# A change to a kernel

A Trainium2 kernel in raw Bass. Each change is traced through the code before it is run; then its result is given, and at the end why.

## The inputs

From the reference program:

~~~python
kernel_name = 'mk_early_fusion_d2_tok_img768_r4_9e3809'
~~~

The reference program's inputs, by name, type and shape:

~~~text
x: float32 [8, 3, 64, 64]
txt: float32 [8, 128, 192]
L0_tok_W0: float32 [64, 48]
L0_tok_b0: float32 [64]
L0_tok_W1: float32 [64, 192]
L0_tok_b1: float32 [64]
L0_tok_W2: float32 [64, 768]
L0_tok_b2: float32 [64]
L0_tok_Wf: float32 [192, 192]
L0_tok_bf: float32 [192]
L0_tok_idx0: int32 [4096]
L0_tok_idx1: int32 [1024]
L0_tok_idx2: int32 [256]
L0_attn_w_qkv: float32 [192, 576]
L0_attn_w_proj: float32 [192, 192]
L0_attn_b_proj: float32 [192]
L0_ffn_gate_w: float32 [192, 8]
L0_ffn_gate_b: float32 [8]
L0_ffn_w1: float32 [8, 192, 768]
L0_ffn_b1: float32 [8, 768]
L0_ffn_w2: float32 [8, 768, 192]
L0_ffn_b2: float32 [8, 192]
L1_attn_ln_in_g: float32 [192]
L1_attn_ln_in_b: float32 [192]
L1_attn_Wk: float32 [768, 192]
L1_attn_Wv: float32 [768, 192]
L1_attn_Wq: float32 [768, 192]
L1_attn_km_w1: float32 [48, 192]
L1_attn_km_b1: float32 [48]
L1_attn_km_w2: float32 [768, 48]
L1_attn_km_b2: float32 [768]
L1_attn_vm_w1: float32 [48, 192]
L1_attn_vm_b1: float32 [48]
L1_attn_vm_w2: float32 [768, 48]
L1_attn_vm_b2: float32 [768]
L1_attn_qm_w1: float32 [48, 192]
L1_attn_qm_b1: float32 [48]
L1_attn_qm_w2: float32 [768, 48]
L1_attn_qm_b2: float32 [768]
L1_attn_lnk_g: float32 [64]
L1_attn_lnk_b: float32 [64]
L1_attn_lnv_g: float32 [64]
L1_attn_lnv_b: float32 [64]
L1_attn_lnq_g: float32 [64]
L1_attn_lnq_b: float32 [64]
L1_attn_Wo: float32 [192, 768]
L1_attn_lr_scale: float32 [12]
L1_attn_Wg: float32 [192, 192]
L1_attn_bg: float32 [192]
L1_ffn_router_w: float32 [192, 8]
L1_ffn_router_b: float32 [8]
L1_ffn_w1: float32 [8, 192, 512]
L1_ffn_w2: float32 [8, 192, 512]
L1_ffn_w3: float32 [8, 512, 192]
~~~

## The kernel

This version passes the check below. Parts that the changes do not touch are left out, as marked.

~~~python
from contextlib import ExitStack
import numpy as np
import concourse.bass as bass
from concourse import mybir
F32 = mybir.dt.float32
BF16 = mybir.dt.bfloat16
I32 = mybir.dt.int32
ACT = mybir.ActivationFunctionType
ALU = mybir.AluOpType
AX = mybir.AxisListType
P = 128
B = 8
C = 192
KT = 96
NT = 3
G = B * NT
NTOK = NT * P
EPS = 1e-5
E = 8
NH0, DH0 = 8, 24
SCALE = DH0 ** -0.5
# ... lines 22 to 24 left out
H, HD = 12, 64
# ... lines 26 to 37 left out
def after(n):
    return n + 1
# ... lines 40 to 106 left out
def tile_of(t, g):
    return t[:, g, :] if type(g) is int else t[:, ds(g, 1), :].rearrange("p a b -> p (a b)")
def column_of(t, g):
    return t[:, g:g + 1] if type(g) is int else t[:, ds(g, 1)]
def stepped(eng, tiles, step):
    step(0, 0, 0)
    step(1, 0, 1)
    with eng.Fori(1, tiles // 2 - 1) as i:
# ... lines 115 to 120 left out
def tokenizer(k):
    nc, d = k.nc, k.d
    with ExitStack() as ctx:
# ... lines 124 to 127 left out
        g0 = sb("g0", [P, 2, 16, 3 * B])
        g1 = sb("g1", [64, 16, 12 * B])
        g2 = sb("g2", [16, 16, 48 * B])
# ... lines 131 to 156 left out
        s_cut, s_tr, s_trs, s_lv, s_lvs, s_up, s_y, s_h, s_hs, s_z, s_st = (
            k.sem("t_" + n) for n in ("cut", "tr", "trs", "lv", "lvs", "up", "y", "h", "hs", "z", "st"))
# ... lines 159 to 166 left out
                            (up1, "up1"), (up2, "up2")):
                sp.dma_start(t[:], d[name]).then_inc(s_w, 16)
            sp.dma_start(bf[:], d["bf"].broadcast_to([P, C])).then_inc(s_w, 16)
            sp.dma_start(k.h[:, :, :].rearrange("p (b t) c -> p b t c", t=NT)[:, :, 2, :],
                         d["txt"].rearrange("b p c -> p b c")).then_inc(s_w, 16)
            sp.wait_ge(s_z, after(1))
            for n in range(0, N0, 8):
                sp.dma_start(k.xs[n * P:(n + 8) * P, :].rearrange("(n p) c -> p n c", p=P),
                             zero[:, :].rearrange("p (a c) -> p a c", a=1).broadcast_to([P, 8, C])).then_inc(k.s_consts, 16)
            sp.wait_ge(s_w, after(16 * 9))
        @block.gpsimd
        def _(pool):
            nc.gpsimd.memset(k.ident[:], 0.0).then_inc(s_id, 1)
            nc.gpsimd.memset(k.half[:], -0.5)
            nc.gpsimd.memset(k.half2[:], 0.5)
            nc.gpsimd.memset(k.ones[:], 1.0).then_inc(s_id, 1)
            pool.wait_ge(s_id, after(2))
            nc.gpsimd.affine_select(out=k.ident[:], in_=k.ident[:], compare_op=ALU.not_equal, fill=1.0, base=0,
                                    pattern=[[-1, P]], channel_multiplier=1).then_inc(s_id, 1)
            pool.wait_ge(s_ix, after(48))
            for j in range(16):
                for t in range(2):
                    nc.gpsimd.indirect_dma_start(g0[:, t, j, :], None, d["x0r"],
                                                 bass.IndirectOffsetOnAxis(ap=ix0[:, t, j:j + 1], axis=0)).then_inc(s_g, 16)
                nc.gpsimd.indirect_dma_start(g1[:, j, :], None, d["x1r"],
                                             bass.IndirectOffsetOnAxis(ap=ix1[:, j:j + 1], axis=0)).then_inc(s_g, 16)
                nc.gpsimd.indirect_dma_start(g2[:, j, :], None, d["x2r"],
                                             bass.IndirectOffsetOnAxis(ap=ix2[:, j:j + 1], axis=0)).then_inc(s_g, 16)
        @block.vector
        def _(dve):
            nc.vector.memset(zero[:], 0.0).then_inc(s_z, 1)
            nc.vector.memset(c0[:], 0.0).then_inc(s_c0, 1)
# ... lines 199 to 210 stand in the diff
                                            ALU.add).then_inc(s_hs, 1)
# ... lines 212 to 223 stand in the diff
                for i in range(2):
                    nc.tensor.transpose(pT1[0:KT, i * 64:(i + 1) * 64],
                                        c1[:, i * 8:(i + 1) * 8, :].rearrange("p j c -> p (j c)"), k.ident[0:64, 0:64])
                flat2 = c2[:, :, :].rearrange("p j c -> p (j c)")
                for i in range(6):
# ... lines 229 to 234 stand in the diff
                for i in range(6):
                    nc.tensor.matmul(pO[0:16, 64:128], t2T[:, i, :], w2T[:, i, :], start=i == 0, stop=i == 5)
                for i in range(2):
                    nc.tensor.matmul(pO[0:64, 0:64], t1T[:, i, :], w1T[:, i, :], start=i == 0, stop=i == 1)
                for t in range(2):
                    last = nc.tensor.matmul(pY[0:64, t, 0:P], w0T[64 * t:64 * t + 48, :], t0T[64 * t:64 * t + 48, :],
                                            start=True, stop=True)
                last.then_inc(s_lv, 1)
# ... lines 243 to 248 stand in the diff
                    for i in range(3):
# ... lines 250 to 264 stand in the diff
                nc.scalar.activation(o2[:], pO[0:16, 64:128], ACT.Copy).then_inc(s_lvs, 1)
                act.wait_ge(s_h, after(b))
                for t in range(2):
                    nc.scalar.activation(yT[:, 0, t * P:(t + 1) * P], pY[0:64, t, 0:P], ACT.Identity,
                                         bias=lb[:, 0:1]).then_inc(s_y, 1)
                act.wait_ge(s_up, after(b + 1))
                for i in (1, 2):
                    nc.scalar.activation(yT[:, i, :], pU[0:64, (i - 1) * 256:i * 256], ACT.Identity,
# ... lines 273 to 278 stand in the diff
    with ExitStack() as ctx:
        sb = lambda n, s, dt=F32: k.sb(n, s, dt, ctx)
        wq = sb("wq", [KT, 2, 2, P])
        wk = sb("wk", [KT, 2, 2, P])
        wv = sb("wv", [KT, 2, C])
        wp = sb("wp", [P, 2, C])
        dsel = sb("dsel", [P, P])
        xn = sb("xn", [P, NT, C])
        xnT = sb("xnT", [KT, 2, NTOK])
        qT = sb("qT", [P, 2, NTOK])
        kz = sb("kz", [P, 2, 4, NTOK])
        va = sb("va", [P, NT, NH0, 32])
        mx = sb("mx", [P, NU])
        pm = sb("pm", [P, 2, 4, NTOK])
        pT = sb("pT", [P, NT, NH0, NTOK])
        oR = sb("oR", [P, 2, NTOK])
        rec = sb("rec", [P, 2, NTOK])
        oN = sb("oN", [P, 2, NTOK])
        S = k.ps("aS", [P, 4, 512], ctx)
        Gp = k.ps("aG", [P, 4, 512], ctx)
        names = ("w", "st", "lk", "var", "root", "pre", "xn", "xt", "xts", "q", "k", "v", "qs", "ks", "vs", "sc", "mx", "ex",
# ... lines 300 to 305 stand in the diff
            order = [(m, t) for m in range(6) for t in range(NT) if (t == 1 or (t == 2 and m % 2)) == on_act]
            return on_act, order.index((n, kt)), len(order)
        @block.sync
        def _(sp):
            k.start_at_one(sp)
            for t, n in ((wq, "wq"), (wk, "wk"), (wv, "wv"), (wp, "wp"), (dsel, "dsel")):
                sp.dma_start(t[:], d[n]).then_inc(s_w, 16)
            sp.wait_ge(s_w, after(80))
        @block.gpsimd
        def _(pool):
            nc.gpsimd.memset(kz[:], 0.0).then_inc(s_pre, 1)
            nc.gpsimd.memset(va[:], 1.0).then_inc(s_pre, 1)
            root_step(k, pool, s_var, s_root)
            pool.wait_ge(s_pre, after(2))
        @block.vector
        def _(dve):
# ... lines 322 to 334 stand in the diff
                dve.wait_ge(s_k, after(b + 1))
# ... lines 336 to 343 stand in the diff
                        dve.wait_ge(s_sc, after(b * NU + u + 1))
                        v.tensor_reduce(mx[:, u:u + 1], S[:, j, 0:NTOK], AX.X, ALU.max, negate=True).then_inc(s_mx, 1)
                def keys(n):
                    for kt in range(NT):
                        if not evacuator(n, kt)[0]:
                            dve.wait_ge(s_pt, after(b * 18 + n * NT + kt + 1))
                            v.tensor_copy(pT[:, kt, 4 * (n % 2):4 * (n % 2) + 4, (n // 2) * P:(n // 2 + 1) * P],
                                          Gp[:, kt, :].rearrange("p (h t) -> p h t", t=P)).then_inc(s_pd, 1)
                maxima(0)
                for n in range(1, 6):
# ... lines 354 to 380 stand in the diff
                last.then_inc(s_xt, 1)
                pe.wait_ge(s_xts, after(2 * b + 2))
                pe.wait_ge(s_or, after(2 * b))
                for g in range(2):
                    for i in range(2):
                        last = mm(Gp[:, 2 + g, 0:NTOK], wq[:, i, g, :], xnT[:, i, :], start=i == 0, stop=i == 1)
                last.then_inc(s_q, 1)
                for g in range(2):
# ... lines 389 to 402 stand in the diff
                        if n:
                            pe.wait_ge(s_ex, after(b * NU + u - 3))
                        mm(S[:, j, 0:NTOK], qT[:, n % 2, (n // 2) * P:(n // 2 + 1) * P], kz[:, n % 2, j, :],
                           start=True, stop=True).then_inc(s_sc, 1)
                def turn(n):
                    pe.wait_ge(s_ex, after(b * NU + 4 * n + 4))
                    for kt in range(NT):
                        if n:
                            on_act, at, of = evacuator(n - 1, kt)
                            pe.wait_ge(s_pa if on_act else s_pd, after(b * of + at + 1))
                        for j in range(4):
                            last = nc.tensor.transpose(Gp[:, kt, j * P:(j + 1) * P], pm[:, n % 2, j, kt * P:(kt + 1) * P], k.ident[:])
                        last.then_inc(s_pt, 1)
                scores(0)
                for n in range(1, 6):
                    scores(n)
                    turn(n - 1)
                turn(5)
                pe.wait_ge(s_pa, after(b * 9 + 9))
                pe.wait_ge(s_pd, after(b * 9 + 9))
                for g in range(2):
                    for j in range(4):
                        for kt in range(NT):
                            last = mm(Gp[32 * j:32 * j + 32, 2 + g, 0:NTOK], va[:, kt, 4 * g + j, :], pT[:, kt, 4 * g + j, :],
                                      start=kt == 0, stop=kt == NT - 1)
# ... lines 428 to 450 stand in the diff
                    for j in range(4):
                        u = 4 * n + j
                        act.wait_ge(s_mx, after(b * NU + u + 1))
                        A(pm[:, n % 2, j, :], S[:, j, 0:NTOK], ACT.Exp, bias=mx[:, u:u + 1]).then_inc(s_ex, 1)
                def keys(n):
                    for kt in range(NT):
                        if evacuator(n, kt)[0]:
                            act.wait_ge(s_pt, after(b * 18 + n * NT + kt + 1))
                            A(pT[:, kt, 4 * (n % 2):4 * (n % 2) + 4, (n // 2) * P:(n // 2 + 1) * P],
                              Gp[:, kt, :].rearrange("p (h t) -> p h t", t=P), ACT.Copy).then_inc(s_pa, 1)
                exps(0)
                for n in range(1, 6):
                    exps(n)
                    keys(n - 1)
                keys(5)
# ... lines 466 to 471 stand in the diff
    with ExitStack() as ctx:
        sb = lambda n, s, dt=F32: k.sb(tag + n, s, dt, ctx)
        w = sb("w", [KT, 2, E])
        bias = sb("bias", [P, E])
        tri = sb("tri", [P, P])
        rank8 = sb("rank8", [P, E])
        seg = sb("seg", [P, E, NC * G])
        starts = sb("starts", [1, ntiles])
        xb = sb("xb", [P, 2, 4, C])
        xT = sb("xT", [KT, 2, 2, 4 * P])
        lg = sb("lg", [P, G, E])
        pr = sb("pr", [P, G, E])
        key = sb("key", [P, G, E])
        oh = sb("oh", [P, E, NC, G])
        m1 = sb("m1", [P, 3, G])
        tot = sb("tot", [P, E, NC, G])
        inc = sb("inc", [P, E, NC, G])
        ne = sb("ne", [P, 3, E])
        nei = sb("nei", [P, E], I32)
        ends = sb("ends", [P, E])
        posf = sb("posf", [P, NC, G])
        cmp = sb("cmp", [1, ntiles, E])
        eidf = sb("eidf", [1, ntiles])
        xo = sb("xo", [P, G, C])
        pX = k.ps(tag + "pX", [P, 2, 2, 512], ctx)
        pL = k.ps(tag + "pL", [P, 2, 512], ctx)
        rounds = G // 4
        pC = k.ps(tag + "pC", [P, 512], ctx)
        pS = k.ps(tag + "pS", [P, 512], ctx)
        s_w, s_c, s_lk, s_xb, s_xo, s_xt, s_xts, s_l, s_ls, s_d, s_oh, s_cnt, s_pos = (
            k.sem(tag + n) for n in ("w", "c", "lk", "xb", "xo", "xt", "xts", "l", "ls", "d", "oh", "cnt", "pos"))
# ... lines 503 to 533 left out
        def _(dve):
# ... lines 535 to 538 left out
            def norm(i, s):
                if not known(i) or i > 1:
                    dve.wait_ge(s_xt, after(i - 1))
                for x_, s_ in ((xb, s_xb), (xo, s_xo)):
                    for t in range(4):
                        g = i * 4 + t
                        v.tensor_scalar(xb[:, s, t, :] if x_ is xb else tile_of(xo, g), tile_of(k.h, g),
                                        column_of(k.mean, g), column_of(k.rstd, g), ALU.subtract, ALU.mult).then_inc(s_, 1)
            def step(i, uses, s):
                if not (known(i) and i >= rounds - 2):
                    norm(i + 2, s)
                dve.wait_ge(s_l, after(i + 1))
                four = lg[:, i * 4:i * 4 + 4, :] if known(i) else lg[:, ds(i * 4, 4), :]
                v.tensor_copy(four, pL[:, s, 0:4 * E].rearrange("p (t e) -> p t e", e=E)).then_inc(s_ls, 1)
            norm(0, 0)
            norm(1, 1)
# ... lines 555 to 563 left out
            link(v.reciprocal(m1[:, 2, :], m1[:, 1, :]))
# ... lines 565 to 575 left out
            if NC == 2:
                link(v.tensor_tensor(m1[:, 0, :], k.wtop[:, 0, :], k.wtop[:, 1, :], ALU.add))
                link(v.reciprocal(m1[:, 1, :], m1[:, 0, :]))
# ... lines 579 to 608 left out
        def _(pe):
            pe.wait_ge(s_w, after(80))
            def turn(i, s):
                pe.wait_ge(s_xb, after(i * 4 + 4))
                if not known(i) or i > 1:
                    pe.wait_ge(s_xts, after(i - 1))
                for t in range(4):
                    for c in range(2):
                        last = nc.tensor.transpose(pX[0:KT, s, c, t * P:(t + 1) * P], xb[:, s, t, c * KT:(c + 1) * KT], k.ident[:])
                last.then_inc(s_xt, 1)
            def step(i, uses, s):
                pe.wait_ge(s_xts, after(i + 1))
                if not known(i) or i > 1:
                    pe.wait_ge(s_ls, after(i - 1))
                for t in range(4):
                    for c in range(2):
                        last = nc.tensor.matmul(pL[:, s, t * E:(t + 1) * E], xT[:, s, c, t * P:(t + 1) * P], w[:, c, :],
                                                start=c == 0, stop=c == 1)
                last.then_inc(s_l, 1)
                if not (known(i) and i >= rounds - 2):
                    turn(i + 2, s)
            turn(0, 0)
            turn(1, 1)
# ... lines 632 to 638 left out
        def _(act):
            def turned(i, s):
                act.wait_ge(s_xt, after(i + 1))
                nc.scalar.activation(xT[:, s, :, :], pX[0:KT, s, :, :], ACT.Copy).then_inc(s_xts, 1)
            def step(i, uses, s):
                act.wait_ge(s_l, after(i + 1))
                if not (known(i) and i >= rounds - 2):
                    turned(i + 2, s)
            turned(0, 0)
            turned(1, 1)
# ... lines 649 to 652 left out
def load_rows(sp, x, src, s_x, s_used, tiles):
# ... lines 654 to 657 left out
    with sp.Fori(0, tiles // 2 - 1) as i:
# ... lines 659 to 676 left out
def experts0(k):
# ... lines 678 to 680 left out
    with ExitStack() as ctx:
# ... lines 682 to 692 left out
        s_on, s_xt, s_xts, s_h, s_hs, s_ht, s_hts, s_y, s_ys = (
# ... lines 694 to 704 left out
        def _(pe):
# ... lines 706 to 722 left out
            def step(n, uses, s):
                e = expert(n)
                pe.wait_ge(s_xts, after(n + 1))
                if not known(n) or n > 1:
                    pe.wait_ge(s_hs, after(n - 1))
                for c in range(2):
                    for f in range(2):
                        last = nc.tensor.matmul(pH[:, s, f, 0:HF], xT[0:KT + c, s, c, :],
                                                w1[0:KT + c, c, ds(e, 1), f * HF:(f + 1) * HF].rearrange("p a f -> p (a f)"),
                                                start=c == 0, stop=c == 1)
                last.then_inc(s_h, 1)
                if not (known(n) and n == N0 - 1):
                    rows(n + 1, uses + s, 1 - s)
                if not (known(n) and n == 0):
                    output(n - 1, 1 - s)
                pe.wait_ge(s_hs, after(n + 1))
                for m in range(NM):
                    last = nc.tensor.transpose(pT[:, m // 3, (m % 3) * P:(m % 3 + 1) * P],
                                               hb[:, s, m // 3, (m % 3) * P:(m % 3 + 1) * P], k.ident[:])
                last.then_inc(s_ht, 1)
# ... lines 743 to 746 left out
        def _(act):
            act.preload_act_table(ACT.Gelu)
            def step(n, uses, s):
                act.wait_ge(s_h, after(n + 1))
                if not known(n) or n > 1:
                    act.wait_ge(s_ht, after(n - 1))
                nc.scalar.activation(hb[:, s, :, :], pH[:, s, :, 0:HF], ACT.Gelu).then_inc(s_hs, 1)
                if not (known(n) and n == 0):
                    store(n - 1, 1 - s)
# ... lines 756 to 774 left out
            def step(n, uses, s):
                if not (known(n) and n == N0 - 1):
                    rows(n + 1, 1 - s)
                if not (known(n) and n == 0):
                    output(n - 1, uses - 1 + s, 1 - s)
                dve.wait_ge(s_ht, after(n + 1))
                nc.vector.tensor_copy(hT[:, s, :, :].rearrange("p (a m) t -> p a (m t)", a=2),
                                      pT[:, :, 0:3 * P]).then_inc(s_hts, 1)
# ... lines 783 to 848 left out
def experts1(k):
    nc, d = k.nc, k.d
    NM = F1 // P
    with ExitStack() as ctx:
# ... lines 853 to 865 left out
        s_xt, s_xts, s_h, s_sl, s_hs, s_ht, s_hts, s_y, s_ys = (
# ... lines 867 to 877 left out
        def _(pe):
# ... lines 879 to 894 left out
            def step(n, uses, s):
                e = expert(n)
                pe.wait_ge(s_xts, after(n + 1))
                if not known(n) or n > 1:
                    pe.wait_ge(s_hs, after(n - 1))
                for p, w in ((pA, w1), (pB, w2)):
                    for c in range(2):
                        last = nc.tensor.matmul(p[:, s, :], xT[:, s, c, :],
                                                w[:, c, ds(e, 1), :].rearrange("p a f -> p (a f)"),
                                                start=c == 0, stop=c == 1)
                    last.then_inc(s_h, 1)
                if not (known(n) and n == N1 - 1):
                    rows(n + 1, uses + s, 1 - s)
                if not (known(n) and n == 0):
                    output(n - 1, 1 - s)
                pe.wait_ge(s_hs, after(n + 1))
                for m in range(NM):
                    last = nc.tensor.transpose(pT[:, m * P:(m + 1) * P], hb[:, s, m * P:(m + 1) * P], k.ident[:])
                last.then_inc(s_ht, 1)
# ... lines 914 to 917 left out
        def _(act):
            act.preload_act_table(ACT.Silu)
            def step(n, uses, s):
                act.wait_ge(s_h, after(n * 2 + 1))
                if not known(n) or n > 1:
                    act.wait_ge(s_hs, after(n - 1))
                nc.scalar.activation(sl[:, s, :], pA[:, s, :], ACT.Silu).then_inc(s_sl, 1)
                act.wait_ge(s_ht, after(n + 1))
                nc.scalar.activation(hT[:, s, :, :].rearrange("p m t -> p (m t)"), pT[:, :], ACT.Copy).then_inc(s_hts, 1)
                if not (known(n) and n == 0):
                    store(n - 1, 1 - s)
# ... lines 929 to 934 left out
        def _(dve):
# ... lines 936 to 943 left out
            def step(n, uses, s):
                dve.wait_ge(s_h, after(n * 2 + 2))
                dve.wait_ge(s_sl, after(n + 1))
                if not known(n) or n > 1:
                    dve.wait_ge(s_ht, after(n - 1))
                nc.vector.tensor_tensor(hb[:, s, :], pB[:, s, :], sl[:, s, :], ALU.mult).then_inc(s_hs, 1)
                if not (known(n) and n == N1 - 1):
                    rows(n + 1, 1 - s)
                if not (known(n) and n == 0):
                    output(n - 1, uses - 1 + s, 1 - s)
# ... lines 954 to 977 left out
def store_result(sp, k, s_o, ready=lambda b: None):
    out = k.d["out"]
    with sp.Fori(0, B) as b:
        ready(b)
        for t in range(NT):
            sp.dma_start(out[ds(b, 1), t * P:(t + 1) * P, :].rearrange("a p c -> p (a c)"),
                         tile_of(k.h, b * NT + t)).then_inc(s_o, 16)
# ... lines 985 to 997 left out
class MemoryWeights:
# ... lines 999 to 1028 left out
    def prepare(self, dve):
# ... lines 1030 to 1041 left out
        link(v.reciprocal(lr[:, 0, :], lr[:, 1, :]))
        link(v.tensor_scalar(lr[:, 1, :], lr[:, 0, :], 0.2, None, ALU.mult))
        link(v.tensor_scalar(lr[:, 2, :], lr[:, 1, :], 1.0, None, ALU.add))
        link(v.reciprocal(lr[:, 0, :], lr[:, 2, :]))
# ... lines 1046 to 1052 left out
def fast_weights(k, y, blocks):
    nc, d = k.nc, k.d
    HF = PW // 2
    with ExitStack() as ctx:
# ... lines 1057 to 1087 left out
        S = sb("S", [P, H // 2, 2, HD])
# ... lines 1089 to 1101 left out
        def _(sp):
# ... lines 1103 to 1105 left out
            with sp.Fori(0, B) as b:
# ... lines 1107 to 1122 left out
        def _(pool):
            gp = nc.gpsimd
            for t in (xf, kz, R, S, U0):
# ... lines 1126 to 1158 left out
            with pool.Fori(0, B - 1) as b:
# ... lines 1160 to 1171 left out
        def _(dve):
            v = nc.vector
            dve.wait_ge(s["c"], after(1))
            def inputs(n):
# ... lines 1176 to 1178 left out
                v.tensor_scalar(dst[0], tile_of(k.h, g), column_of(k.mean, g), column_of(k.rstd12, g),
# ... lines 1180 to 1205 left out
            def unit_keys(n, c):
# ... lines 1207 to 1209 left out
                v.reciprocal(sm[:, UNIT, 3, :], sm[:, UNIT, 2, :]).then_inc(s["rt"], 1)
# ... lines 1211 to 1228 left out
            def chunk(n, c, more, next_=True):
                first, m, cm = c == 0, n + 2, (c + 2) % NT
                if more:
# ... lines 1232 to 1240 left out
                for lv in range(LEVELS):
# ... lines 1242 to 1247 left out
                    if more and lv == 1:
# ... lines 1249 to 1257 left out
                if more:
# ... lines 1259 to 1264 left out
                for g3 in range(NG):
                    if c < NT - 1:
                        dve.wait_ge(s["su"], after(n * NG + g3 + 1))
                        src = b_(g3)[:, 256:512].rearrange("p (q a c) -> p q a c", q=2, a=2)
                        for o in (0, 64):
                            dst = S[o:o + 64, 2 * g3:2 * g3 + 2, o // 64, :]
# ... lines 1271 to 1279 left out
                if more:
# ... lines 1281 to 1294 left out
            with dve.Fori(0, B - 1) as b:
# ... lines 1296 to 1300 left out
        def _(pe):
            mm = nc.tensor.matmul
            def ahead(step, n, c):
# ... lines 1304 to 1310 left out
                if step == 1:
                    pe.wait_ge(s["xts"], after(n * 3 + 3))
                    for m in range(3):
                        mm(pj[64:64 + MOD, 1, m * P:(m + 1) * P], ma[:, m, :], x0[:], start=True, stop=False)
                        last = mm(pj[64:64 + MOD, 1, m * P:(m + 1) * P], mb[:, m, :], x1[:], start=False, stop=True)
                    last.then_inc(s["hd"], 1)
                if step in (2, 3, 4):
# ... lines 1318 to 1322 left out
                    for f in range(2):
                        mm(pj[:, f, 0:HF], x0[:], wa[:, m, f * HF:(f + 1) * HF], start=True, stop=False)
                        last = mm(pj[:, f, 0:HF], xk[0:KB, m, :], wb[:, m, f * HF:(f + 1) * HF], start=False, stop=True)
# ... lines 1326 to 1340 left out
            def decays(n, c):
                pe.wait_ge(s["trs"], after(n * 4 + 4))
                pe.wait_ge(s["kz"], after(n * 4 + 4))
                for g3 in range(NG):
                    if g3 == 2:
                        pe.wait_ge(s["kas"], after(n * NG + 1))
                    for hh in range(4):
                        h = 4 * g3 + hh
                        last = mm(pj[:, g3 % 2, hh * P:(hh + 1) * P], kz[:, h, :], kq[:, c, h // 2, 0, :], start=True, stop=True)
                    last.then_inc(s["ka"], 1)
            def chunk(n, c, more, next_=True):
# ... lines 1352 to 1354 left out
                for g3 in range(NG):
                    for hh in range(4):
                        h = 4 * g3 + hh
                        last = mm(b_(g3)[:, hh * P:(hh + 1) * P], kz[:, h, :], kq[:, c, h // 2, 1, :], start=True, stop=True)
# ... lines 1359 to 1368 left out
                for lv in range(LEVELS):
                    j = n * (LEVELS * NG) + lv * NG
                    for g3 in range(NG):
# ... lines 1372 to 1375 left out
                        for hh in range(4):
                            h = 4 * g3 + hh
                            last = mm(a_(g3)[:, hh * P:(hh + 1) * P], AT[:, c, h, :], T[:, h, :], start=True, stop=True)
# ... lines 1379 to 1381 left out
                    if more and lv == 2:
                        ahead(3, m, cm)
                    for g3 in range(NG):
# ... lines 1385 to 1387 left out
                        for hh in range(4):
                            h = 4 * g3 + hh
                            last = mm(b_(g3)[:, hh * P:(hh + 1) * P], (U0 if lv == 0 else U)[:, h, :], X[:, h, :],
                                      start=True, stop=True)
                        last.then_inc(s["my"], 1)
                    if more and lv < 2:
# ... lines 1394 to 1399 left out
                    if more and lv == 0:
# ... lines 1401 to 1404 left out
                else:
                    for g3 in range(NG):
                        pe.wait_ge(s["mus"], after(n * (LEVELS * NG) + (LEVELS - 1) * NG + g3 + 1))
                        for q in range(2):
                            pr = 2 * g3 + q
                            last = mm(a_(g3)[:, q * P:(q + 1) * P], kq[:, c, pr, 0, :],
                                      S[:, pr, :, :].rearrange("p a c -> p (a c)"), start=True, stop=True)
                        last.then_inc(s["ks"], 1)
                for g3 in range(NG):
                    pe.wait_ge(s["r"], after(n * NG + g3 + 1))
                    for hh in range(4):
                        h = 4 * g3 + hh
                        last = mm(b_(g3)[:, hh * P:hh * P + 96], U[:, h, :], R[:, g3, hh * HD:hh * HD + 96], start=True, stop=True)
                    last.then_inc(s["dd"], 1)
                if more:
                    ahead(4, m, cm)
                for g3 in range(NG):
                    pe.wait_ge(s["dds"], after(n * NG + g3 + 1))
                    for q in range(2):
                        pr = 2 * g3 + q
                        o = a_(g3)[:, q * P:(q + 1) * P]
                        if not first:
                            mm(o, S[:, pr, :, :].rearrange("p a c -> p (a c)"), kq[:, c, pr, 1, :], start=True, stop=False,
                               skip_group_check=True)
                        for e in range(2):
                            h = 2 * pr + e
                            last = mm(a_(g3)[64 * e:64 * e + 64, q * P:(q + 1) * P], D[:, h * HD:(h + 1) * HD], PT[:, h, :],
                                      start=first, stop=True, skip_group_check=True)
                    last.then_inc(s["ot"], 1)
                    if c < NT - 1:
                        for q in range(2):
                            pr = 2 * g3 + q
                            last = mm(b_(g3)[:, 256 + q * P:256 + (q + 1) * P], kb[:, c, pr * P:(pr + 1) * P],
# ... lines 1438 to 1441 left out
                if more:
                    ahead(5, m, cm)
                pe.wait_ge(s["ots"], after(n * NG + 3))
                for q in range(H // 2):
                    last = mm(a_(0)[:, 256:256 + C], oT[:, q, :], woT[:, q, :], start=q == 0, stop=q == H // 2 - 1)
# ... lines 1447 to 1452 left out
            with pe.Fori(0, B - 1) as b:
# ... lines 1454 to 1458 left out
        def _(act):
            A = nc.scalar.activation
            act.preload_act_table(ACT.Gelu)
# ... lines 1462 to 1490 left out
            def chunk(n, c, more, next_=True):
# ... lines 1492 to 1497 left out
                for lv in range(LEVELS):
# ... lines 1499 to 1502 left out
                    if more and lv != 1:
# ... lines 1504 to 1507 left out
                    if more:
# ... lines 1509 to 1514 left out
                if more:
# ... lines 1516 to 1520 left out
                if more:
# ... lines 1522 to 1527 left out
            with act.Fori(0, B - 1) as b:
# ... lines 1529 to 1532 left out
def gate(k, y):
    nc, d = k.nc, k.d
    with ExitStack() as ctx:
# ... lines 1536 to 1555 left out
        def _(dve):
# ... lines 1557 to 1559 left out
            def norm(i, s):
                if not known(i) or i > 1:
                    dve.wait_ge(s_xt, after(i - 1))
                for t in range(2):
                    g = i * 2 + t
                    v.tensor_scalar(xb[:, s, t, :], tile_of(k.h, g), column_of(k.mean, g), column_of(k.rstd, g),
                                    ALU.subtract, ALU.mult).then_inc(s_x, 1)
            def step(i, uses, s):
                if not (known(i) and i >= rounds - 2):
                    norm(i + 2, s)
                dve.wait_ge(s_sg, after(i + 1))
                for t in range(2):
                    v.tensor_tensor(sg[:, s, t, :], sg[:, s, t, :], tile_of(ym, i * 2 + t), ALU.mult).then_inc(s_m, 1)
                dve.wait_ge(s_m, after(i * 2 + 2))
                for t in range(2):
                    v.tensor_tensor(tile_of(k.h, i * 2 + t), tile_of(k.h, i * 2 + t), sg[:, s, t, :], ALU.add).then_inc(s_h, 1)
                dve.wait_ge(s_h, after(i * 2 + 2))
                for t in range(2):
                    v.bn_stats(tile_of(k.stats, i * 2 + t), tile_of(k.h, i * 2 + t)).then_inc(s_st, 1)
            norm(0, 0)
            norm(1, 1)
# ... lines 1581 to 1583 left out
        def _(pe):
            pe.wait_ge(s_w, after(16))
            pe.wait_ge(s_on, after(1))
            def turn(i, s):
                pe.wait_ge(s_x, after(i * 2 + 2))
                if not known(i) or i > 1:
                    pe.wait_ge(s_xts, after(i - 1))
                for t in range(2):
                    for c in range(2):
                        last = nc.tensor.transpose(pX[0:KT, s, (2 * c + t) * P:(2 * c + t + 1) * P],
                                                   xb[:, s, t, c * KT:(c + 1) * KT], k.ident[:])
                last.then_inc(s_xt, 1)
            def step(i, uses, s):
                pe.wait_ge(s_xts, after(i + 1))
                if not known(i) or i > 1:
                    pe.wait_ge(s_sg, after(i - 1))
                for t in range(2):
                    for c in range(2):
                        last = nc.tensor.matmul(pG[:, s, t * C:(t + 1) * C], xT[0:KT + c, s, c, t * P:(t + 1) * P],
                                                wg[0:KT + c, c, :], start=c == 0, stop=c == 1)
                last.then_inc(s_g, 1)
                if not (known(i) and i >= rounds - 2):
                    turn(i + 2, s)
            turn(0, 0)
            turn(1, 1)
            stepped(pe, rounds, step)
        @block.scalar
        def _(act):
            act.preload_act_table(ACT.Sigmoid)
            def turned(i, s):
                act.wait_ge(s_xt, after(i + 1))
                if not known(i) or i > 1:
                    act.wait_ge(s_g, after(i - 1))
                nc.scalar.activation(xT[0:KT, s, :, :].rearrange("p c t -> p (c t)"), pX[0:KT, s, :], ACT.Copy).then_inc(s_xts, 1)
            def step(i, uses, s):
                act.wait_ge(s_g, after(i + 1))
                if not known(i) or i > 1:
                    act.wait_ge(s_h, after((i - 1) * 2))
                nc.scalar.activation(sg[:, s, :, :].rearrange("p t c -> p (t c)"), pG[:, s, 0:2 * C], ACT.Sigmoid).then_inc(s_sg, 1)
                if not (known(i) and i >= rounds - 2):
                    turned(i + 2, s)
            turned(0, 0)
            turned(1, 1)
            stepped(act, rounds, step)
def build(nc, d, stop=99):
    with ExitStack() as ctx:
        k = Core(nc, ctx, d)
        y = nc.dram_tensor("m_y", (NTOK * B, C), F32, kind="Internal").ap()
# ... lines 1632 to 1658 left out
def hostprep(inputs):
# ... lines 1660 to 1662 left out
    for lv, p in enumerate((1, 2, 4)):
        n = 64 // p
        a[f"x{lv}r"] = x.reshape(B, 3, n, p, n, p).transpose(2, 4, 0, 3, 5, 1).reshape(n * n, B * p * p * 3)
# ... lines 1666 to 1685 left out
    def heads(w):
        o = np.zeros((2, KT, NH0, 32), np.float32)
        o[..., 0:DH0] = w.reshape(2, KT, NH0, DH0)
        return o.reshape(2, KT, 2, P).transpose(1, 0, 2, 3)
    tiles = lambda w: w.reshape(2, KT, -1).transpose(1, 0, 2)
    a["wq"], a["wk"], a["wv"] = heads(w[:, 0:C]), heads(w[:, C:2 * C]), tiles(w[:, 2 * C:])
    wp = np.zeros((2, 4, 32, C), np.float32)
    wp[:, :, 0:DH0] = f("L0_attn_w_proj").reshape(2, 4, DH0, C)
    wp[0, 0, DH0] = f("L0_attn_b_proj")
    a["wp"] = wp.reshape(2, P, C).transpose(1, 0, 2)
    sel = np.zeros((4, 32, 4, 32), np.float32)
    for j in range(4):
        sel[j, DH0, j] = 1
    a["dsel"] = sel.reshape(P, P)
# ... lines 1700 to 1705 left out
    w1[0:KT] = f("L0_ffn_w1").reshape(E, 2, KT, F0).transpose(2, 1, 0, 3)
    w1[KT, 1] = f("L0_ffn_b1")
    a["e0w1"] = w1
    a["e0w2"] = f("L0_ffn_w2").reshape(E, F0 // P, P, C).transpose(2, 0, 1, 3)
    a["e0b2"] = f("L0_ffn_b2")[None]
    a["e1w1"] = f("L1_ffn_w1").reshape(E, 2, KT, F1).transpose(2, 1, 0, 3)
    a["e1w2"] = f("L1_ffn_w2").reshape(E, 2, KT, F1).transpose(2, 1, 0, 3)
    a["e1w3"] = f("L1_ffn_w3").reshape(E, F1 // P, P, C).transpose(2, 0, 1, 3)
    wa = np.zeros((P, 3, PW), np.float32)
    wb = np.zeros((KB, 3, PW), np.float32)
    ma = np.zeros((P, 3, MOD), np.float32)
    mb = np.zeros((P, 3, MOD), np.float32)
    for m, n in enumerate("kvq"):
        w, m1 = f(f"L1_attn_W{n}").T, f(f"L1_attn_{n}m_w1").T
        wa[:, m], wb[0:64, m] = w[0:P], w[P:]
        wb[64:64 + MOD, m], wb[64 + MOD, m] = f(f"L1_attn_{n}m_w2").T, f(f"L1_attn_{n}m_b2")
        ma[:, m], mb[0:64, m] = m1[0:P], m1[P:]
    a["wa"], a["wb"], a["ma"], a["mb"] = wa, wb, ma, mb
    a["mbias"] = np.stack([f(f"L1_attn_{n}m_b1") for n in "kvq"], 1)
    a["lin"] = np.stack([f("L1_attn_ln_in_g"), f("L1_attn_ln_in_b")])[None]
    a["gb"] = np.stack([np.stack([f(f"L1_attn_ln{n}_g"), f(f"L1_attn_ln{n}_b")]) for n in "kvq"])[None]
    a["lr_scale"] = f("L1_attn_lr_scale")[None]
    a["up"] = np.triu(np.ones((P, P), np.float32), 1)
    t, s = np.arange(P)[:, None], np.arange(P)[None, :]
    corner = np.zeros((P, LEVELS, P), np.int32)
    for i, lv in enumerate(range(7 - LEVELS, 7)):
        corner[:, i] = (t >> (lv + 1) == s >> (lv + 1)) & ((t >> lv) & 1 == 1) & ((s >> lv) & 1 == 0)
    a["corner"] = corner
    a["eye"] = np.tile(np.eye(BLK, dtype=np.float32), (UNITS, 1, 1))
    a["woT"] = f("L1_attn_Wo").T.reshape(H // 2, P, C).transpose(1, 0, 2)
    wg = np.zeros((KT + 1, 2, C), np.float32)
    wg[0:KT] = tiles(f("L1_attn_Wg").T)
    wg[KT, 1] = f("L1_attn_bg")
    a["wg"] = wg
    return {n: np.ascontiguousarray(v) for n, v in a.items()}
STOP = 99
def kernel(**inputs):
    import concourse.bacc as bacc
    from concourse.bass_utils import run_bass_kernel_spmd
    arrays = hostprep(inputs)
    nc = bacc.Bacc("TRN2", target_bir_lowering=False, num_devices=1)
    d = {n: nc.dram_tensor("in_" + n, v.shape, mybir.dt.from_np(v.dtype), kind="ExternalInput").ap()
         for n, v in arrays.items()}
    d["out"] = nc.dram_tensor("out", (B, NTOK, C), F32, kind="ExternalOutput").ap()
    build(nc, d, STOP)
    r = run_bass_kernel_spmd(nc, [{"in_" + n: v for n, v in arrays.items()}], core_ids=[0])
    return r.results[0]["out"]
~~~

## The check

Each version is built for the chip and then run in the instruction-level simulator with its race detector on. The run must end, and the outputs must be finite and agree with the reference within bounds. A version can fail by a data race, a semaphore race, a deadlock, NaN or inf, wrong values, a read of memory that it has not written, or a refusal by the build. The simulator fills memory that was never written with NaN and refuses most reads of bytes that still belong to an earlier tile.

## Change 1, to the kernel above

~~~diff
--- before.py
+++ after.py
@@ -199,12 +199,15 @@
             dve.wait_ge(s_c0, after(1))
             dve.wait_ge(s_g, 64 * 16)
             dve.wait_ge(s_w, after(16 * 9))
-            with dve.Fori(0, B) as b:
+            def cut(b):
                 dve.wait_ge(s_tr, after(b))
                 nc.vector.tensor_copy(c0[:, :, 0:48].rearrange("p t (j c) -> p t j c", c=3),
                                       g0[:, :, :, ds(b * 3, 3)])
                 nc.vector.tensor_copy(c1[:], g1[:, :, ds(b * 12, 12)])
                 nc.vector.tensor_copy(c2[:], g2[:, :, ds(b * 48, 48)]).then_inc(s_cut, 1)
+            def step(b, last=False):
+                if not last:
+                    cut(b + 1)
                 dve.wait_ge(s_h, after(b + 1))
                 for t in range(2):
                     nc.vector.tensor_tensor(tile_of(k.h, b * NT + t), pH[:, t * C:(t + 1) * C], bf[:],
@@ -212,12 +215,16 @@
                 dve.wait_ge(s_hs, after(2 * b + 2))
                 for t in range(NT):
                     nc.vector.bn_stats(tile_of(k.stats, b * NT + t), tile_of(k.h, b * NT + t)).then_inc(s_st, 1)
+            cut(0)
+            with dve.Fori(0, B - 1) as b:
+                step(b)
+            step(B - 1, True)
             dve.wait_ge(s_st, after(G))
         @block.tensor
         def _(pe):
             pe.wait_ge(s_id, after(3))
             pe.wait_ge(s_w, after(16 * 9))
-            with pe.Fori(0, B) as b:
+            def turn(b):
                 pe.wait_ge(s_cut, after(b + 1))
                 pe.wait_ge(s_trs, after(3 * b))
                 nc.tensor.transpose(pT0[:, 0:P], c0[:, :, :].rearrange("p t c -> p (t c)"), k.ident[:])
@@ -229,6 +236,7 @@
                     last = nc.tensor.transpose(pT1[:, P + i * 16:P + (i + 1) * 16], flat2[:, i * P:(i + 1) * P],
                                                k.ident[0:16, 0:16])
                 last.then_inc(s_tr, 1)
+            def step(b, end=False):
                 pe.wait_ge(s_trs, after(3 * b + 3))
                 pe.wait_ge(s_y, after(5 * b))
                 pe.wait_ge(s_lvs, after(2 * b))
@@ -243,6 +251,8 @@
                 pe.wait_ge(s_lvs, after(2 * b + 2))
                 nc.tensor.matmul(pU[0:64, 256:512], o2[:], up2[:], start=True, stop=True)
                 nc.tensor.matmul(pU[0:64, 0:256], o1[:], up1[:], start=True, stop=True).then_inc(s_up, 1)
+                if not end:
+                    turn(b + 1)
                 pe.wait_ge(s_y, after(5 * b + 5))
                 pe.wait_ge(s_hs, after(2 * b))
                 for t in range(2):
@@ -250,15 +260,21 @@
                         last = nc.tensor.matmul(pH[:, t * C:(t + 1) * C], yT[:, i, t * P:(t + 1) * P], wfT[:, i, :],
                                                 start=i == 0, stop=i == 2)
                 last.then_inc(s_h, 1)
+            turn(0)
+            with pe.Fori(0, B - 1) as b:
+                step(b)
+            step(B - 1, True)
         @block.scalar
         def _(act):
             act.wait_ge(s_w, after(16 * 9))
-            with act.Fori(0, B) as b:
+            act.preload_act_table(ACT.Identity)
+            def turned(b):
                 act.wait_ge(s_tr, after(b + 1))
                 act.wait_ge(s_lv, after(b))
                 nc.scalar.activation(t0T[:], pT0[:, 0:P], ACT.Copy).then_inc(s_trs, 1)
                 nc.scalar.activation(t1T[:].rearrange("p i t -> p (i t)"), pT1[0:KT, 0:128], ACT.Copy).then_inc(s_trs, 1)
                 nc.scalar.activation(t2T[:].rearrange("p i t -> p (i t)"), pT1[:, 128:224], ACT.Copy).then_inc(s_trs, 1)
+            def step(b, end=False):
                 act.wait_ge(s_lv, after(b + 1))
                 act.wait_ge(s_up, after(b))
                 nc.scalar.activation(o1[:], pO[0:64, 0:64], ACT.Copy).then_inc(s_lvs, 1)
@@ -273,6 +289,12 @@
                                          bias=lb[:, i:i + 1]).then_inc(s_y, 1)
                 act.wait_ge(s_y, after(5 * b + 4))
                 act.sem_inc(s_y, 1)
+                if not end:
+                    turned(b + 1)
+            turned(0)
+            with act.Fori(0, B - 1) as b:
+                step(b)
+            step(B - 1, True)
 def attention(k):
     nc, d = k.nc, k.d
     NU = NT * NH0
@@ -300,6 +322,7 @@
                  "pt", "pa", "pd", "pv", "or", "dn", "rc", "on", "pj", "hs")
         (s_w, s_st, s_lk, s_var, s_root, s_pre, s_xn, s_xt, s_xts, s_q, s_k, s_v, s_qs, s_ks, s_vs, s_sc, s_mx, s_ex,
          s_pt, s_pa, s_pd, s_pv, s_or, s_dn, s_rc, s_on, s_pj, s_hs) = (k.sem("a_" + n) for n in names)
+        token_rows = lambda t: S[:, 2 + t // 2, (t % 2) * C:(t % 2 + 1) * C]
         block = ctx.enter_context(nc.Block())
         def evacuator(n, kt):
             on_act = kt == 1 or (kt == 2 and n % 2)
@@ -322,13 +345,15 @@
             v = nc.vector
             stats_of_h(k, dve, s_lk, s_var, s_root)
             dve.wait_ge(s_pre, after(2))
-            with dve.Fori(0, B) as b:
+            def norm(b):
                 dve.wait_ge(s_xt, after(b))
                 for t in range(NT):
                     v.tensor_scalar(xn[:, t, :], tile_of(k.h, b * NT + t), column_of(k.mean, b * NT + t),
                                     column_of(k.rstd, b * NT + t), ALU.subtract, ALU.mult).then_inc(s_xn, 1)
+            def turned(b):
                 dve.wait_ge(s_xt, after(b + 1))
                 v.tensor_copy(xnT[:, 1, :], Gp[0:KT, 1, 0:NTOK]).then_inc(s_xts, 1)
+            def projected(b):
                 dve.wait_ge(s_q, after(b + 1))
                 for g in range(2):
                     v.tensor_scalar(qT[:, g, :], Gp[:, 2 + g, 0:NTOK], SCALE, None, ALU.mult).then_inc(s_qs, 1)
@@ -336,8 +361,11 @@
                 for j in range(4):
                     v.tensor_copy(kz[32 * j:32 * j + 32, 1, j, :], Gp[32 * j:32 * j + 32, 1, 0:NTOK]).then_inc(s_ks, 1)
                 dve.wait_ge(s_v, after(b + 1))
-                v.tensor_copy(va[:, :, :, 0:DH0],
-                              S[:, 0:NT, 0:C].rearrange("p t (h c) -> p t h c", c=DH0)).then_inc(s_vs, 1)
+                v.tensor_copy(va[:, 0:2, :, 0:DH0],
+                              S[:, 0, 0:2 * C].rearrange("p (t h c) -> p t h c", h=NH0, c=DH0)).then_inc(s_vs, 1)
+                v.tensor_copy(va[:, 2, :, 0:DH0],
+                              S[:, 1, 0:C].rearrange("p (h c) -> p h c", c=DH0)).then_inc(s_vs, 1)
+            def batch(b, more):
                 def maxima(n):
                     for j in range(4):
                         u = 4 * n + j
@@ -354,27 +382,37 @@
                     maxima(n)
                     keys(n - 1)
                 keys(5)
+                if more:
+                    norm(b + 1)
+                    turned(b + 1)
                 for g in range(2):
                     dve.wait_ge(s_dn, after(b * 2 + g + 1))
-                    v.reciprocal(rec[:, g, :], Gp[:, g, 0:NTOK]).then_inc(s_rc, 1)
+                    v.reciprocal(rec[:, g, :], S[:, g, 0:NTOK]).then_inc(s_rc, 1)
                 for g in range(2):
                     dve.wait_ge(s_rc, after(b * 2 + g + 1))
                     v.tensor_tensor(oN[:, g, :], oR[:, g, :], rec[:, g, :], ALU.mult).then_inc(s_on, 1)
+                if more:
+                    projected(b + 1)
+                dve.wait_ge(s_pj, after(b * NT + NT))
                 for t in range(NT):
-                    dve.wait_ge(s_pj, after(b * NT + t + 1))
-                    v.tensor_tensor(tile_of(k.h, b * NT + t), tile_of(k.h, b * NT + t), S[:, t, 0:C],
+                    v.tensor_tensor(tile_of(k.h, b * NT + t), tile_of(k.h, b * NT + t), token_rows(t),
                                     ALU.add).then_inc(s_hs, 1)
                 dve.wait_ge(s_hs, after(b * NT + NT))
                 for t in range(NT):
                     v.bn_stats(tile_of(k.stats, b * NT + t), tile_of(k.h, b * NT + t)).then_inc(s_st, 1)
+            norm(0)
+            turned(0)
+            projected(0)
+            with dve.Fori(0, B - 1) as b:
+                batch(b, True)
+            batch(B - 1, False)
             dve.wait_ge(s_st, after(G))
         @block.tensor
         def _(pe):
             mm = nc.tensor.matmul
             pe.wait_ge(s_w, after(80))
-            with pe.Fori(0, B) as b:
+            def queries_keys(b):
                 pe.wait_ge(s_xn, after(NT * b + NT))
-                pe.wait_ge(s_rc, after(2 * b))
                 for i in range(2):
                     for t in range(NT):
                         last = nc.tensor.transpose(Gp[0:KT, i, t * P:(t + 1) * P], xn[:, t, i * KT:(i + 1) * KT], k.ident[:])
@@ -389,14 +427,18 @@
                     for i in range(2):
                         last = mm(Gp[:, g, 0:NTOK], wk[:, i, g, :], xnT[:, i, :], start=i == 0, stop=i == 1)
                 last.then_inc(s_k, 1)
-                pe.wait_ge(s_hs, after(NT * b))
+            def values(b):
+                pe.wait_ge(s_rc, after(2 * b))
                 for t in range(NT):
                     for i in range(2):
-                        last = mm(S[:, t, 0:C], xnT[:, i, t * P:(t + 1) * P], wv[:, i, :], start=i == 0, stop=i == 1)
+                        last = mm(S[:, t // 2, (t % 2) * C:(t % 2 + 1) * C], xnT[:, i, t * P:(t + 1) * P], wv[:, i, :],
+                                  start=i == 0, stop=i == 1)
                 last.then_inc(s_v, 1)
+            def batch(b, more):
                 pe.wait_ge(s_qs, after(2 * b + 2))
                 pe.wait_ge(s_ks, after(8 * b + 8))
-                pe.wait_ge(s_vs, after(b + 1))
+                pe.wait_ge(s_vs, after(2 * b + 2))
+                pe.wait_ge(s_hs, after(NT * b))
                 def scores(n):
                     for j in range(4):
                         u = 4 * n + j
@@ -428,23 +470,34 @@
                     last.then_inc(s_pv, 1)
                 for g in range(2):
                     pe.wait_ge(s_or, after(2 * b + g + 1))
-                    mm(Gp[:, g, 0:NTOK], dsel[:], oR[:, g, :], start=True, stop=True).then_inc(s_dn, 1)
+                    mm(S[:, g, 0:NTOK], dsel[:], oR[:, g, :], start=True, stop=True).then_inc(s_dn, 1)
+                if more:
+                    queries_keys(b + 1)
                 pe.wait_ge(s_on, after(2 * b + 2))
                 for t in range(NT):
                     for g in range(2):
-                        last = mm(S[:, t, 0:C], oN[:, g, t * P:(t + 1) * P], wp[:, g, :], start=g == 0, stop=g == 1)
+                        last = mm(token_rows(t), oN[:, g, t * P:(t + 1) * P], wp[:, g, :], start=g == 0, stop=g == 1)
                     last.then_inc(s_pj, 1)
+                if more:
+                    values(b + 1)
+            queries_keys(0)
+            values(0)
+            with pe.Fori(0, B - 1) as b:
+                batch(b, True)
+            batch(B - 1, False)
         @block.scalar
         def _(act):
             A = nc.scalar.activation
             act.preload_act_table(ACT.Exp)
             act.wait_ge(s_pre, after(2))
-            with act.Fori(0, B) as b:
+            def turned(b):
                 act.wait_ge(s_xt, after(b + 1))
                 A(xnT[:, 0, :], Gp[0:KT, 0, 0:NTOK], ACT.Copy).then_inc(s_xts, 1)
+            def projected(b):
                 act.wait_ge(s_k, after(b + 1))
                 for j in range(4):
                     A(kz[32 * j:32 * j + 32, 0, j, :], Gp[32 * j:32 * j + 32, 0, 0:NTOK], ACT.Copy).then_inc(s_ks, 1)
+            def batch(b, more):
                 def exps(n):
                     if n >= 2:
                         act.wait_ge(s_pt, after(b * 18 + (n - 2) * NT + NT))
@@ -466,6 +519,14 @@
                 for g in range(2):
                     act.wait_ge(s_pv, after(b * 2 + g + 1))
                     A(oR[:, g, :], Gp[:, 2 + g, 0:NTOK], ACT.Copy).then_inc(s_or, 1)
+                if more:
+                    turned(b + 1)
+                    projected(b + 1)
+            turned(0)
+            projected(0)
+            with act.Fori(0, B - 1) as b:
+                batch(b, True)
+            batch(B - 1, False)
 def route(k, tag, top, ntiles, gw, gb):
     nc, d = k.nc, k.d
     NC = top
~~~

### Trace

1. Hunks in order.
- Tokenizer DVE: `cut(b)` split off. `cut(0)` runs first, `cut(b + 1)` at the head of `step(b)`. Buffers c0, c1, c2; semaphores s_tr, s_cut.
- Tokenizer PE: `turn(b)` split off, `turn(b + 1)` placed after the s_up matmuls. Touches pT0, pT1.
- Tokenizer ACT: `turned(b)` split off to the end of step b-1, plus `preload_act_table(ACT.Identity)`. Touches t0T, t1T, t2T.
- Attention: `token_rows(t)` names S bank 2 (t=0,1) and bank 3 (t=2).
- Attention DVE: norm, turned, projected of b+1 move into batch b. va is filled by two copies, so s_vs rises by 2. The reciprocal reads S 0,1. One s_pj wait precedes all three adds.
- Attention PE: queries_keys, values, batch. The s_rc wait moves to values and the s_hs wait to batch. dn goes to S 0,1, projection to S 2,3, values to S 0,1.
- Attention ACT: turned and projected of b+1 close batch b.

2. Tokenizer c buffers. Could `cut(b + 1)` overwrite c0 under transposes of b? `dve.wait_ge(s_tr, after(b))` evaluated at b+1 asks for b+1 increments, so `turn(b)` has finished. s_tr sits on the last transpose, and the Trainium skill's TensorE page says matmuls start and complete in program order. At b=0, `cut(0)` needs only the start value; at b=6, `cut(7)` reads g0 columns 21:24 of 24 and g2 columns 336:384 of 384. In bounds. The memset of c0 is ordered by the s_c0 wait.

3. pT0 and pT1. `turn(b + 1)` waits for s_cut b+2 and s_trs 3b+3. The three ACT copies of b are exactly those. Reads by ACT at that time are of pY and pU, and by DVE of pH, which carry other names; the allocation lines are left out. The printed extents (pU a full 512 columns, pY indexed by t with 0:P inside) suit separate banks, and nothing printed shows sharing.

4. t0T, t1T, t2T. `turned(b + 1)` waits s_lv b+1, whose increment is on the last level matmul of b, after the readers of t2T and t1T. Good. PE `step(b + 1)` waits s_trs 3b+6, s_y 5b+5, s_lvs 2b+2, all of which ACT reaches.

5. Does the tokenizer cycle? DVE step 0: `cut(1)` needs s_tr 1, from `turn(0)`. PE step 0: levels, s_up, `turn(1)` needs s_cut 2 (given). ACT step 0: o1, o2, four yT pieces, the extra s_y, then `turned(1)` needs s_tr 2, which PE raises before waiting s_y 5. No cycle. Middle trip b=3: `cut(4)` needs s_tr 4, from `turn(3)` in step 2. Last, step(7, True): no look-ahead anywhere, final counts s_tr 8, s_trs 24, s_y 40. `after` adds one throughout.

6. The Python changes: `end` on PE avoids the assigned local `last`; on DVE `last` is only a parameter there. `ds(0, 3)` with a plain integer is a constant slice; its definition is left out. `tile_of` and `column_of` take the integer branch for peeled trips. Identity is an activation this block already uses, and preload takes other functions elsewhere.

7. Attention xn and xnT. `norm(b + 1)` waits s_xt b+1, so transposes of b are done. `turned(b + 1)` on both engines waits s_xt b+2; those transposes are behind `values(b)` and q/k of b in PE order, so xnT has no remaining reader. s_xts gets one increment from each engine, and PE takes 2b+2 before it can raise s_xt again, so neither engine can supply the other's count.

8. Gp 0,1. With the s_rc wait gone, can transposes of b+1 hit a live read? dn no longer uses Gp. The last readers are the key evacuations, closed by s_pa 9b+9 and s_pd 9b+9: kt=1 six times plus kt=2 on three odd n makes 9, and 18-9=9. k matmuls into Gp 0,1 come after the s_xts wait for 2b+4.

9. Gp 2,3. q of b+1 follows `pe.wait_ge(s_or, after(2 * b))` at b+1, i.e. 2b+2, both ACT reads of PV. `turn(0)` in the next batch has no evacuation wait, but batch opened on s_qs 2b+4 and s_ks 8b+16. Closed.

10. S 0,1. dn writes after `turn(5)` waited s_ex for b*24+24, hence every maximum and exponential is finished. `values(b + 1)` waits s_rc 2b+2, so both reciprocals have read. DVE copies va only after s_v b+2. The first scores wait s_vs 2b+4 with two increments a batch: counts agree.

11. S 2,3. The projection of b follows scores of b in PE order with their readers done. DVE waits s_pj 3b+3 before any add, needed since t=0 and t=1 share bank 2. `scores(0)` of b+1 waits s_hs 3b+3. While DVE adds from banks 2,3, PE can only be at values in banks 0,1 or stopped at that wait.

12. Accumulation groups. t=0 runs i=0,1 to stop, then t=1 starts in the same bank at column 192. first_mm clears bits, not data, according to the skill's PSUM page, and the t=0 group is complete; columns 0:192 and 192:384 are disjoint, within 512. No sum is cut.

13. Shapes. `S[:, 0, 0:2 * C]` is 384 = 2·8·24, against va[:, 0:2, :, 0:24]. The second is 192 = 8·24. Column 24 of va keeps the memset 1.0.

14. va, qT, kz, oR, rec, oN. va/qT/kz of b+1 are written after s_v, s_q, s_k of b+1, later on PE than all scores and PV of b. oR of b+1 needs s_pv, after PE waited s_on 2b+2, so DVE's reads of oR and rec are done. oN of b+1 is written after DVE took s_pj 3b+3. mx is rewritten only after s_sc of b+1, behind all s_ex of b.

15. Could attention hang? DVE in batch b: `norm(b+1)` (free), `turned(b+1)` needs PE transposes, which need s_or (ACT) and s_xn (given). ACT after oR does its turned, so s_xts reaches 2b+4. DVE reciprocals and oN give s_on. DVE `projected(b+1)` then needs s_v, for which PE must first do the projection (needs only s_on) and values (s_rc, given). ACT projected needs s_k, issued before the s_on wait. Then s_pj is already met. Trip 0 and trip 6 behave alike; batch(7, False) drops every look-ahead on all three engines.

16. Another possibility is the norm of b+1 reading statistics too early. Mean and rstd for all G tiles come from `stats_of_h` before the loop, and k.h tiles of b+1 are untouched by the adds of b.

17. Weighing: no step leads to a failure. The riskiest new access is `values(b + 1)` writing S 0,1 while DVE finishes batch b; `pe.wait_ge(s_rc, after(2 * b))` with the move of projection rows to S 2,3 closes it. Residual doubt lies in the left-out PSUM allocation and `ds`. The forecast is a pass.

Verdict before the run: it passes the check (chance of passing: 88 in 100).

### Result

The version passed the check.

## Why change 1 passed

A near version failed with a data race:

~~~text
PsumBankConflict: PSUM bank conflict (core 0): DVE READ(aS) and the earlier PE WRITE(aS) both use PSUM bank 2, partitions 0-31, and nothing orders them: the earlier instruction is PE instruction #1398 and engine DVE is only synchronized with PE instructions through #1396.
Prior Instruction I-1517 :  PE Matmult out=[dt.float32@aS_set+1216:[[2048, 128], [1, 192]]] in=[dt.float32@wp_set+192:[[384, 128], [1, 192]], dt.float32@oN_set+512:[[768, 128], [1, 128]]] start_tensor_calc=False stop_tensor_calc=True tile_size=(128, 128) tile_position=(0, 0)  update:S[a_pj]++1
[cut]
~~~

From that version to this one:

~~~diff
--- before.py
+++ after.py
@@ -394,6 +394,6 @@
                 if more:
                     projected(b + 1)
+                dve.wait_ge(s_pj, after(b * NT + NT))
                 for t in range(NT):
-                    dve.wait_ge(s_pj, after(b * NT + t + 1))
                     v.tensor_tensor(tile_of(k.h, b * NT + t), tile_of(k.h, b * NT + t), token_rows(t),
                                     ALU.add).then_inc(s_hs, 1)
@@ -1800,5 +1800,5 @@
     a["wg"] = wg
     return {n: np.ascontiguousarray(v) for n, v in a.items()}
-STOP = 2
+STOP = 99
 def kernel(**inputs):
     import concourse.bacc as bacc
~~~

The weakest place is the new packing of `token_rows`: `S[:, 2 + t // 2, (t % 2) * C:(t % 2 + 1) * C]` puts projection rows t=0 and t=1 in one PSUM bank, 2. PE raises s_pj after each t, so a count for t=0 says nothing of the t=1 matmuls into that bank. The single `dve.wait_ge(s_pj, after(b * NT + NT))` before the loop holds every add until all three rows are written.

The near version waited `after(b * NT + t + 1)` inside the loop. Its message names a PE write at aS+1216 = 2·512+192, which is t=1, reading oN+512 = 384+128, which is g=1, t=1. DVE was ordered only through #1396, two before #1398, matching t=0's last matmul. So the t=0 add could read columns 0:192 while t=1 was written.

By the code, in batches with `more` true `projected(b + 1)` first waits on s_v, raised later on PE than the projection. `batch(B - 1, False)` lacks that cover, so it is likely where the conflict arose.

The rule, from message and PSUM page alike, is that PE and DVE on one bank and quadrant collide even at disjoint columns. The old kernel gave each t its own bank through `S[:, t, 0:C]`.

On a chip. No chip run of this version is shown, and a pass in the simulator leaves that open.

The trace in hindsight. The forecast was right. Step 11 decided it: it noted that t=0 and t=1 share bank 2 and quoted the full count 3b+3; the near run confirms that pair. One clause there is loose but harmless: "PE can only be at values in banks 0,1 or stopped at that wait". With `more`, DVE has already taken s_v b+2 in `projected(b + 1)`, so values are finished before any add and PE can only be held at one of the waits that open the next batch, all ahead of its scores. Step 17 ranked the s_rc reuse above the bank 2 pair, though the near run failed on bank 2. Step 3 leaned on unprinted PSUM allocation, step 6 on unprinted `ds`, step 16 on unprinted `stats_of_h`; the pass settles those doubts for the simulator.

To carry over. When a change packs outputs that had separate PSUM banks into one, check that the reader on another engine waits for the last write into that bank, and check the peeled last trip, where look-ahead waits that hid the gap are absent.
